# A change to a kernel

A Trainium2 kernel in raw Bass. Each change is traced through the code before it is run; then its result is given, and at the end why.

## The inputs

The reference program's inputs, by name, type and shape:

~~~text
x: float32 [3125, 128]
src: int32 [50000]
dst: int32 [50000]
edge_weight1: float32 [50000, 1]
L1_gnn_W: float32 [128, 128]
L1_gnn_att_src: float32 [4, 32]
L1_gnn_att_dst: float32 [4, 32]
L1_gnn_bias: float32 [128]
L1_gnn_gamma: float32 [128]
L1_gnn_beta: float32 [128]
L2_gnn_W_in: float32 [128, 128]
L2_gnn_b_in: float32 [128]
L2_gnn_Wq: float32 [2, 128, 128]
L2_gnn_bq: float32 [2, 128]
L2_gnn_Wk: float32 [2, 128, 128]
L2_gnn_bk: float32 [2, 128]
L2_gnn_Wv: float32 [2, 128, 128]
L2_gnn_bv: float32 [2, 128]
L2_gnn_We: float32 [2, 1, 128]
L2_gnn_Wskip: float32 [2, 128, 128]
L2_gnn_bskip: float32 [2, 128]
L2_gnn_Wbeta: float32 [2, 384, 1]
L2_gnn_bn_gamma: float32 [2, 128]
L2_gnn_bn_beta: float32 [2, 128]
L3_gnn_Wn: float32 [128, 128]
L3_gnn_bn: float32 [128]
L3_gnn_WQ: float32 [4, 128, 128]
L3_gnn_bQ: float32 [4, 128]
L3_gnn_WK: float32 [4, 128, 128]
L3_gnn_bK: float32 [4, 128]
L3_gnn_WV: float32 [4, 128, 128]
L3_gnn_bV: float32 [4, 128]
L3_gnn_WO: float32 [4, 128, 128]
L3_gnn_bO: float32 [4, 128]
L3_gnn_ln_g: float32 [4, 128]
L3_gnn_ln_b: float32 [4, 128]
L3_gnn_Wout: float32 [128, 128]
L3_gnn_bout: float32 [128]
~~~

## The kernel

This version passes the check below. Parts that the changes do not touch are left out, as marked.

~~~python
from contextlib import ExitStack
import concourse.bass as bass
from concourse import mybir
ALU = mybir.AluOpType
ACT = mybir.ActivationFunctionType
X = mybir.AxisListType.X
F32 = mybir.dt.float32
I32 = mybir.dt.int32
BF16 = mybir.dt.bfloat16
U8 = mybir.dt.uint8
P = 128
D = 128
HEADS = 4
RANKS = 4
RING = 4
RECORDS = 8
GROUP = 5
L1_LAYERS, L2_LAYERS, L3_LAYERS = 1, 2, 4
STEPS = 16
MASKED = 1e30
UNSET = -1e29
# ... lines 22 to 25 left out
RANK_VECTOR_TILES = 12
LN_VECTOR_TILES = 15
class Count:
    def __init__(self, sem, base=0):
        self.sem, self.base, self.n = sem, base, 0
    def did(self, instruction, by=1):
        instruction.then_inc(self.sem, by)
        self.n += by
        return self.n
    def need(self, engine, mark):
        if isinstance(self.base, int) and self.base + mark == 0:
            return
        engine.wait_ge(self.sem, self.base + mark)
def spread(ap, axis, n):
    shape = list(ap.shape)
    return ap.unsqueeze(axis).to_broadcast(shape[:axis] + [n] + shape[axis:])
def program(nc, a, out):
    N = a["x"].shape[0]
    E = a["src"].shape[0]
    T = -(-N // P)
    NP = T * P
    LAST = N - (T - 1) * P
    GROUPS = T // GROUP
# ... lines 49 to 51 left out
    IC = -(-(E // RANKS + T + E // (RANKS * P) + 3 * RECORDS) // P)
    ITEMS = P * IC
    C = D // HEADS
# ... lines 55 to 57 left out
    with ExitStack() as ctx:
        def sb(name, shape, dt=F32):
            return ctx.enter_context(nc.sbuf_tensor(name, shape, dt))
        def sem(name):
            return ctx.enter_context(nc.semaphore(name))
# ... lines 63 to 70 left out
        tables = [nc.dram_tensor(f"table{n}", [NP, w], F32).ap() for n, w in enumerate(row_width)]
        x_all = sb("x_all", [P, T, D])
        h_all = sb("h_all", [P, T, D])
        stage = sb("stage", [P, T * 512])
        acc = sb("acc", [P, T * HEADS * (C + 2)])
        ta = sb("ta", [P, T, D])
        tb = sb("tb", [P, T, D])
        rows = sb("rows", [P, RING, RANKS, 256])
        prod = sb("prod", [P, RANKS, D])
        pv = sb("pv", [P, RING, RANKS, HEADS * (C + 2)])
        slot = sb("slot", [P, RING, SLOT])
        sources = sb("sources", [P, RING, RANKS])
        ident = sb("ident", [P, P])
# ... lines 84 to 89 stand in the diff
        x_id = sb("x_id", [P, T], I32)
        run_max = sb("run_max", [P, T, HEADS])
        qe = sb("qe", [P, T, HEADS])
        s = sb("s", [P, RANKS + 1, HEADS])
        s_w = sb("s_w", [P, RANKS, HEADS])
        mx = sb("mx", [P, HEADS])
# ... lines 96 to 98 left out
        htile = sb("htile", [P, GROUP, D])
        hT = sb("hT", [P, GROUP, D])
        sm = sb("sm", [P, 12, T])
        eps_ln = sb("eps_ln", [P, 1])
        ln_stats = sb("ln_stats", [P, T, 6])
        ln_mv = sb("ln_mv", [P, T, 2])
        left = sb("left", [P, T])
        n_blk = sb("n_blk", [1, 4, T])
        n_blk_i = sb("n_blk_i", [1, 2, T], I32)
# ... lines 108 to 121 left out
        ps = ctx.enter_context(nc.psum_tensor("ps", [P, 8, 512], F32))
# ... lines 123 to 137 left out
        w_in = sb("w_in", [P, 4 * D])
        b_in = sb("b_in", [P, 4 * D])
        w_out = sb("w_out", [P, D])
        v_out = sb("v_out", [P, 3 * D])
# ... lines 142 to 148 left out
        def into_L3(l):
            return into_layer([a[f"L3_gnn_W{k}"][l] for k in ("K", "V", "Q")],
                              [a[f"L3_gnn_b{k}"][l] for k in ("K", "V", "Q")])
# ... lines 152 to 155 left out
        def out_of_L3(l):
            return [(w_out[:, :], a["L3_gnn_WO"][l])] + [
                (v_out[:, k * D:(k + 1) * D], a[f"L3_gnn_{n}"][l].partition_broadcast(P))
                for k, n in enumerate(("bO", "ln_g", "ln_b"))]
        params_in = Count(sem("params_in"))
        loaded = Count(sem("loaded"))
        x_gathered = Count(sem("x_gathered"))
        out_stored = Count(sem("out_stored"))
        stored = Count(sem("stored"))
        scattered = Count(sem("scattered"))
        vector_did = Count(sem("vector_did"))
        scalar_did = Count(sem("scalar_did"))
        tensor_did = Count(sem("tensor_did"))
        pool_did = Count(sem("pool_did"))
        hots_ready, hots_used = sem("hots_ready"), sem("hots_used")
# ... lines 171 to 176 stand in the diff
        scan_gathered = [[sem(f"scan_gathered{j}_{r}") for r in range(RANKS)] for j in range(2)]
        h_copied = sem("h_copied")
        scan_did, scan_free, scan_slots_free = sem("scan_did"), sem("scan_free"), sem("scan_slots_free")
        record_did = sem("record_did")
        sources_loaded = [sem(f"sources_loaded{j}") for j in range(RING)]
        slot_loaded = [sem(f"slot_loaded{j}") for j in range(RING)]
        rows_gathered_in = [[sem(f"rows_gathered{n}_{j}") for j in range(RING)] for n in range(1 + L2_LAYERS + L3_LAYERS)]
        pool_go, sync_go, vector_go, scalar_go = sem("pool_go"), sem("sync_go"), sem("vector_go"), sem("scalar_go")
        step_did = sem("step_did")
        shifted, exp_did, summed, ring_free = sem("shifted"), sem("exp_did"), sem("summed"), sem("ring_free")
        V, A, G, Q = nc.vector, nc.scalar, nc.gpsimd, nc.sync
        def vec_op(ins):
            vector_did.need(V, vector_did.did(ins))
        def act_op(ins):
            scalar_did.need(A, scalar_did.did(ins))
        def tiles(engine, quad):
            word = engine.value_load(tile_row.bitcast(I32)[0:1, bass.ds(quad, 1)], min_val=0, max_val=0x7FFFFFFF)
            return [engine.snap((word >> (8 * j)) & 31).with_bounds(min_val=0, max_val=T - 1) for j in range(4)]
        flat = lambda t3: t3.rearrange("p t d -> p (t d)")
# ... lines 196 to 241 left out
            def _(pool):
                pool_did.did(G.memset(src_e, 0))
                pool_did.did(G.memset(w_e, 0.0))
                pool_did.did(G.memset(dst_e, NULL_KEY))
                pool_did.did(G.iota(iota_i[:, :], [[1, P]], 0, 0))
                pool_did.did(G.iota(part_i[:, :], [[0, 1]], 0, 1))
                pool_did.did(G.memset(onesf[:, :], 1.0))
# ... lines 249 to 263 left out
        with nc.Block() as block:
# ... lines 265 to 279 left out
            def _(pe):
                nc.tensor.matmul(hist, zero_b, zero_b[:, 0:T], start=True, stop=False,
                                 skip_group_check=True).then_inc(hots_used, 2)
                with pe.Fori(0, EC // CHUNK // 2) as q:
                    for b in range(2):
# ... lines 285 to 288 left out
                        mm.then_inc(hots_used, 1)
# ... lines 290 to 292 left out
            def _(pool):
                for k in range(RANKS):
                    pool_did.did(G.tensor_copy(ebs.bitcast(I32)[:, :, k], src_e[:, k:k + EC]))
                    pool_did.did(G.tensor_copy(ebs[:, :, RANKS + k], w_e[:, k:k + EC]))
            @block.sync
            def _(sp):
                pool_did.need(sp, pool_did.n)
                stored.did(sp.dma_start(edge_rows.rearrange("(p e) k -> p (e k)", p=P),
                                        ebs.rearrange("p e k -> p (e k)")), 16)
                stored.need(sp, stored.n)
# ... lines 303 to 311 left out
            def _(pool):
                pool_did.did(G.iota(n_i[:, :], [[P, T]], 0, 1))
            @block.vector
            def _(dve):
                vec_op(V.tensor_copy(cnt, hist))
                pool_did.need(dve, pool_did.n)
                vec_op(V.tensor_copy(n_rev, n_i[:, :]))
                vec_op(V.tensor_scalar(n_rev, n_rev, -1.0, 4095.0, ALU.mult, ALU.add))
                vec_op(V.tensor_scalar(key, cnt, 4095.0, 4096.0, ALU.min, ALU.mult))
                vec_op(V.tensor_tensor(key, key, n_rev, ALU.add))
            @block.tensor
            def _(pe):
                vector_did.need(pe, vector_did.n)
                nc.tensor.matmul(ps[:, 1, 0:T], below[:, :], cnt, start=True, stop=True)
                nc.tensor.matmul(ps[:, 2, 0:T], onesf[:, :], cnt, start=True, stop=True)
                tensor_did.did(nc.tensor.transpose(ps[0:T, 3, 0:P], key, ident[:, :]))
            @block.scalar
            def _(act):
                tensor_did.need(act, tensor_did.n)
                scalar_did.did(A.copy(keyT[:, :], ps[0:T, 3, 0:P]))
            @block.sync
            def _(sp):
                scalar_did.need(sp, scalar_did.n)
                stored.did(sp.dma_start(key_row, keyT[:, :]), 16)
                stored.need(sp, stored.n)
                loaded.did(sp.dma_start(flat(ta[:, :, :]), key_row.rearrange("t p -> (t p)").partition_broadcast(P)), 16)
                loaded.need(sp, loaded.n)
        keys_ready = vector_did.n + 9
        with nc.Block() as block:
            @block.vector
            def _(dve):
# ... lines 343 to 356 left out
                rest = slice(RANK_VECTOR_TILES, T)
# ... lines 358 to 360 left out
            def _(act):
                vector_did.need(act, keys_ready)
                for t in range(RANK_VECTOR_TILES, T):
                    act_op(A.activation(flat(h_all[:, :, :]), flat(ta[:, :, :]), ACT.Sign, bias=sm[:, 5, t:t + 1],
                                        accum_out=pos[:, t:t + 1]))
            @block.gpsimd
            def _(pool):
                for t in range(T):
                    vector_did.need(pool, min(keys_ready + 2 * t + 2, vector_did.n))
                    scattered.did(G.indirect_dma_start(
                        out=ranked, out_offset=bass.IndirectOffsetOnAxis(ap=pos_i[:, t:t + 1], axis=0),
                        in_=rec[:, t, :], in_offset=None), 16)
            @block.sync
            def _(sp):
                scattered.need(sp, scattered.n)
                loaded.did(sp.dma_start(rec[:, :, :], ranked.rearrange("(t p) c -> p t c", p=P)), 16)
                loaded.need(sp, loaded.n)
        def vector_block(*steps):
            with nc.Block() as block:
                @block.vector
                def _(dve):
                    for step in steps:
                        vec_op(step())
# ... lines 384 to 386 left out
                def _(sp):
                    for dst, src in copies:
                        loaded.did(sp.dma_start(dst, src), 16)
                    loaded.need(sp, loaded.n)
# ... lines 391 to 398 left out
            def _(pe):
                tensor_did.did(nc.tensor.transpose(ps[0:T, 0, 0:P], node_deg[:, :], ident[:, :]))
            @block.vector
            def _(dve):
                tensor_did.need(dve, tensor_did.n)
                vec_op(V.tensor_reduce(maxT[:, :], ps[0:T, 0, 0:P], X, ALU.max))
        with nc.Block() as block:
            @block.tensor
            def _(pe):
                tensor_did.did(nc.tensor.transpose(ps[0:1, 1, 0:T], maxT[:, :], ident[0:T, 0:T]))
            @block.vector
            def _(dve):
                tensor_did.need(dve, tensor_did.n)
                row = lambda k: n_blk[:, k, :]
                vec_op(V.tensor_scalar(row(0), ps[0:1, 1, 0:T], float(RANKS - 1), None, ALU.add))
                vec_op(V.tensor_copy(n_blk_i[:, 0, :], row(0)))
                vec_op(V.tensor_scalar(n_blk_i[:, 1, :], n_blk_i[:, 0, :], 2, None, ALU.arith_shift_right))
                vec_op(V.tensor_copy(row(0), n_blk_i[:, 1, :]))
                vec_op(V.tensor_tensor_scan(row(2), onesf[0:1, 0:T], row(0), 0.0, ALU.mult, ALU.add))
                vec_op(V.tensor_tensor(row(1), row(2), row(0), ALU.subtract))
                vec_op(V.memset(row(3), 0.0))
# ... lines 420 to 432 stand in the diff
            @block.gpsimd
            def _(pool):
                pool_did.did(G.iota(item_i[:, :], [[1, IC]], 0, IC))
        with nc.Block() as block:
            @block.tensor
            def _(pe):
                tensor_did.did(nc.tensor.matmul(ps[:, 2, 0:4 * T], onesf[0:1, :], n_blk[:, :, :].rearrange("p k t -> p (k t)"),
                                                start=True, stop=True))
            @block.vector
            def _(dve):
# ... lines 443 to 445 left out
                blocks, before, upto = per_tile[:, 0, :], per_tile[:, 1, :], per_tile[:, 2, :]
# ... lines 447 to 478 left out
            def _(pool):
                for t in range(T):
                    x_gathered.did(G.indirect_dma_start(
                        out=x_all[:, t, :], out_offset=None, in_=a["x"],
                        in_offset=bass.IndirectOffsetOnAxis(ap=x_id[:, t:t + 1], axis=0)), 16)
                x_gathered.need(pool, x_gathered.n)
# ... lines 485 to 495 left out
        def layer_norm(dst, src, relu=False, gamma=None, beta=None, stats_at=None, factors_only=False):
            stats, mean_var, rstd, shift = ln_stats[:, :, :], ln_mv[:, :, :], sm[:, 0, :], sm[:, 1, :]
            with nc.Block() as block:
                @block.vector
                def _(dve):
                    if stats_at is None:
                        for t in range(T):
                            mark = vector_did.did(V.bn_stats(stats[:, t, :], src[:, t, :]))
                        vector_did.need(dve, mark)
                    else:
                        dve.wait_ge(stats_did, stats_at)
                    for t in range(T):
                        mark = vector_did.did(V.bn_aggr(mean_var[:, t, :], stats[:, t, :]))
# ... lines 509 to 532 left out
                def _(act):
# ... lines 534 to 538 left out
                    for t in range(LN_VECTOR_TILES, T):
                        scalar_did.did(A.activation(dst[:, t, :], src[:, t, :], ACT.Relu if relu else ACT.Identity,
                                                    bias=shift[:, t:t + 1], scale=rstd[:, t:t + 1]))
        layer_norm(None, x_all[:, :, :], factors_only=True)
        TW = row_width[0]
        table_rows = stage[:, 0:T * TW].rearrange("p (t d) -> p t d", d=TW)
        y2_all = sb("y2_all", [P, T])
        index_of = sb("index_of", [P, RECORDS], I32)
        record = sb("record", [P, RECORDS, SLOT])
        with nc.Block() as block:
# ... lines 549 to 560 stand in the diff
                    sp.sem_inc(record_stored[j], 16)
        with nc.Block() as block:
            @block.scalar
            def _(act):
                for t in range(T):
                    scalar_did.did(A.activation(h_all[:, t, :], x_all[:, t, :], ACT.Relu, bias=sm[:, 1, t:t + 1],
# ... lines 567 to 575 left out
            def _(dve):
                vec_op(V.memset(table_rows[:, :, D + 1:TW], 0.0))
                n = dve.value_load(counts[0:1, 1:2], min_val=1, max_val=ITEMS // RECORDS - 2)
                with dve.Fori(0, n) as q:
                    tile_of = tiles(dve, q * 2) + tiles(dve, q * 2 + 1)
                    for j in range(RECORDS):
# ... lines 582 to 586 left out
                        rest = left[:, bass.ds(t, 1)]
# ... lines 588 to 595 left out
            def _(pool):
                n = pool.value_load(counts[0:1, 1:2], min_val=1, max_val=ITEMS // RECORDS - 2)
                with pool.Fori(0, n) as q:
                    for j in range(RECORDS):
                        pool.wait_ge(record_did, q * (5 * RECORDS) + (5 * j + 2))
                        pool.sem_inc(pool_go, 1)
                        G.indirect_dma_start(
                            out=record[:, j, 0:2 * RANKS], out_offset=None, in_=edge_rows,
                            in_offset=bass.IndirectOffsetOnAxis(ap=index_of[:, j:j + 1], axis=0)
                        ).then_inc(record_gathered[j], 16)
            @block.sync
            def _(sp):
# ... lines 608 to 614 left out
                for j in range(RECORDS):
                    sp.wait_ge(record_stored[j], n * 16 + 16)
                    sp.sem_inc(sync_go, 1)
        projections, groups_added = [0], [0]
        ln_flat = ln_stats[:, :, :].rearrange("p t k -> p (t k)")
        def project(src, weight, bias, dst_of, cols, table=None, width=0, afterwards=(), plus=None,
                    dst=None, stats=False):
            added = groups_added[0]
            groups_added[0] += GROUPS if plus is not None else 0
            base = projections[0] * T
            projections[0] += 1
            with nc.Block() as block:
                @block.scalar
                def _(act):
                    with act.Fori(0, T // GROUP) as q:
                        A.copy(htile[:, :, :].rearrange("p k d -> p (k d)"),
                               src[:, bass.ds(q * (GROUP * D), GROUP * D)]).then_inc(staged_tile, 1)
                        act.wait_ge(transposed, q + (base // GROUP + 1))
                        act.wait_ge(projected, q * GROUP + (base + 1))
                        hT_flat = hT[:, :, :].rearrange("p k d -> p (k d)")
                        A.copy(hT_flat[:, 0:4 * D], ps[:, 5, :])
                        A.copy(hT_flat[:, 4 * D:GROUP * D], ps[:, 6, 0:D]).then_inc(turned, 1)
                @block.tensor
                def _(pe):
                    with pe.Fori(0, T // GROUP) as q:
                        pe.wait_ge(staged_tile, q + (base // GROUP + 1))
                        for k in range(GROUP):
                            mm = nc.tensor.transpose(ps[:, 5 + k // 4, (k % 4) * D:(k % 4) * D + D], htile[:, k, :], ident[:, :])
                        mm.then_inc(transposed, 1)
                        pe.wait_ge(turned, q + (base // GROUP + 1))
                        for k in range(GROUP):
                            pe.wait_ge(evacuated, q * GROUP + (base + k + 1))
# ... lines 647 to 649 left out
                def _(dve):
                    with dve.Fori(0, T // GROUP) as q:
                        for k in range(GROUP):
                            dve.wait_ge(projected, q * GROUP + (base + k + 2))
# ... lines 654 to 659 left out
                        if plus is not None:
                            group = bass.ds(q * (GROUP * D), GROUP * D)
                            dve.wait_ge(evacuated, q * GROUP + (base + 2 * GROUP))
                            V.tensor_tensor(plus[:, group], plus[:, group], dst[:, group], ALU.add).then_inc(group_added, 1)
                            if stats:
                                dve.wait_ge(group_added, q + (added + 1))
                                for k in range(GROUP):
                                    V.bn_stats(ln_flat[:, bass.ds(q * (GROUP * 6) + k * 6, 6)],
                                               plus[:, bass.ds(q * (GROUP * D) + k * D, D)]).then_inc(stats_did, 1)
                    for n, step in enumerate(afterwards):
                        if n == 0:
                            dve.wait_ge(evacuated, base + GROUP + T)
# ... lines 672 to 682 left out
                elif table is not None:
                    @block.gpsimd
                    def _(pool):
                        for t in range(T):
                            pool.wait_ge(evacuated, base + GROUP + t + 1)
                            scattered.did(G.indirect_dma_start(
                                out=table, out_offset=bass.IndirectOffsetOnAxis(ap=node_id[:, t:t + 1], axis=0),
                                in_=stage[:, t * width:t * width + table.shape[1]], in_offset=None), 16)
                        scattered.need(pool, scattered.n)
        def scatter(table, width, meanwhile=()):
            with nc.Block() as block:
                @block.vector
                def _(dve):
                    for step in meanwhile:
                        vec_op(step())
                @block.gpsimd
                def _(pool):
                    for t in range(T):
                        scattered.did(G.indirect_dma_start(
                            out=table, out_offset=bass.IndirectOffsetOnAxis(ap=node_id[:, t:t + 1], axis=0),
                            in_=stage[:, t * width:t * width + table.shape[1]], in_offset=None), 16)
                    scattered.need(pool, scattered.n)
# ... lines 705 to 726 left out
        STEP = MESSAGES + RANKS * 26
        scatter(tables[0], TW, (lambda: V.memset(u_all, 0.0), lambda: V.memset(state[:, :], 0.0)))
        with nc.Block() as block:
            @block.sync
            def _(sp):
                n = sp.value_load(counts[0:1, 2:3], min_val=2, max_val=ITEMS // 2 - 1)
                with sp.Fori(0, n) as q:
                    for j in range(2):
                        sp.wait_ge(scan_slots_free, q * 2 + (j + 1))
                        sp.sem_inc(sync_go, 1)
# ... lines 737 to 741 left out
            def _(pool):
                n = pool.value_load(counts[0:1, 2:3], min_val=2, max_val=ITEMS // 2 - 1)
                with pool.Fori(0, n) as q:
                    for j in range(2):
                        pool.wait_ge(scan_slots_in[j], q * (16 * GROUP) + 16 * GROUP)
                        for r in range(RANKS):
                            pool.wait_ge(scan_free, q * (2 * RANKS) + (j * RANKS + r + 1))
                            pool.sem_inc(pool_go, 1)
# ... lines 750 to 765 left out
            def _(dve):
# ... lines 767 to 769 left out
                class Messages:
                    def __init__(self, j, pair, g):
                        self.j, self.pair, self.part = j, pair, 0
                        self.y2 = spread(y2_all[:, bass.ds(g * GROUP, GROUP)], 1, RANKS)
                    def next(self, did):
# ... lines 775 to 828 left out
                        elif part == 13:
                            V.memset(e_t3[:, 0, 0:1], 0.0).then_inc(scan_slots_free, 1)
                        self.mark = did.n
                def totals(j, g, base, ahead):
# ... lines 833 to 843 left out
                    dve.wait_ge(scan_did, base)
                    m_u, m_st, m_t2 = 0, 0, 0
                    for r in range(RANKS):
# ... lines 847 to 901 left out
                        V.memset(r_hu[:, 0:1], 0.0).then_inc(scan_free, 1)
# ... lines 903 to 918 left out
                with dve.Fori(0, n) as q:
                    base = dve.snap(q * (2 * STEP) + (ready + STEP))
# ... lines 921 to 933 left out
            def _(dve):
                vec_op(V.tensor_tensor(ta[:, :, :], total_v, h_all[:, :, :], ALU.mult))
                vec_op(V.tensor_reduce(k5, ta[:, :, :], X, ALU.add))
                vec_op(V.tensor_scalar(k4, node_deg[:, :], 1.0, None, ALU.max))
                vec_op(V.reciprocal(k4, k4))
            @block.scalar
            def _(act):
                for t in range(T):
                    scalar_did.did(A.activation(tb[:, t, :], total_v[:, t, :], ACT.Square, accum_out=k6[:, t:t + 1]))
                scalar_did.need(act, scalar_did.n)
                scalar_did.did(A.activation(nrm, k6, ACT.Sqrt))
# ... lines 945 to 964 left out
            def _(act):
                scalar_did.did(A.activation(k1, k1, ACT.Ln))
# ... lines 967 to 974 left out
            def _(act):
                scalar_did.did(A.activation(k1, k1, ACT.Tanh))
        vector_block(
# ... lines 978 to 990 left out
            lambda: V.tensor_tensor(k5, k5, k1, ALU.mult),
            lambda: V.tensor_scalar(k2, y2_all[:, :], -1.0, 1.0, ALU.mult, ALU.add),
            lambda: V.tensor_tensor(k2, k2, k1, ALU.mult),
            lambda: V.tensor_tensor(k2, k2, ratio, ALU.mult),
            lambda: V.tensor_tensor(ta[:, :, :], h_all[:, :, :], spread(k5, 2, D), ALU.mult),
            lambda: V.tensor_tensor(x_all[:, :, :], x_all[:, :, :], ta[:, :, :], ALU.add),
# ... lines 997 to 1003 stand in the diff
            Ch = D // heads
            extra = 2 if kind == "weighted" else 1
            W = heads * (Ch + extra)
# ... lines 1007 to 1012 stand in the diff
                    for dst, src in loads:
                        params_in.did(sp.dma_start(dst, src), 16)
                    n = sp.value_load(counts[0:1, 0:1], min_val=2, max_val=ITEMS // RING - 2)
                    before = sp.snap(n * phase)
                    steps_before = sp.snap(n * (phase * RING * STEPS) + (phase * STEPS + 1))
                    with sp.Fori(0, n) as q:
                        for j in range(RING):
                            item = slots[bass.ds(q * RING + j, 1), :, :].rearrange("o p k -> p (o k)")
                            sp.wait_ge(step_did, steps_before + q * (RING * STEPS) + (j * STEPS + 1))
                            sp.dma_start(sources[:, j, :], item[:, 0:RANKS]).then_inc(sources_loaded[j], 16)
                            sp.wait_ge(ring_free, before * RING + q * RING + (j + 1))
                            sp.dma_start(slot[:, j, RANKS:3 * RANKS], item[:, RANKS:3 * RANKS]).then_inc(slot_loaded[j], 16)
                    params_in.need(sp, params_in.n)
                @block.gpsimd
# ... lines 1027 to 1033 stand in the diff
                            pool.sem_inc(pool_go, 1)
                            for r in range(RANKS):
                                G.indirect_dma_start(
# ... lines 1037 to 1063 stand in the diff
                    before = dve.snap(n * phase)
                    steps_before = dve.snap(n * (phase * RING * STEPS) + ((phase + RING) * STEPS + 1))
                    def scale_sums(did, t, j):
                        sums = acc[:, bass.ds(t * (HEADS * (C + 2)), W)].rearrange("p (h c) -> p h c", h=heads)
                        return did.did(V.tensor_tensor(sums, sums, spread(alpha[:, j, 0:heads], 2, Ch + extra), ALU.mult))
                    def add_item(did, t, j, scaled, last=False):
                        sums = acc[:, bass.ds(t * (HEADS * (C + 2)), W)]
                        did.need(dve, scaled)
                        did.did(V.tensor_tensor(sums, sums, ps[:, j % 2, 0:W], ALU.add), by=STEPS - did.n if last else 1)
                    def step(quad, k, t, t_old=None):
                        first = t_old is None
                        did = Count(step_did, dve.snap(steps_before + quad * (RING * STEPS) + k * STEPS))
                        number = dve.snap(before * RING + quad * RING)
                        def op(ins):
                            did.need(dve, did.did(ins))
                        SM, S, NM = s[:, :, 0:heads], s[:, 0:RANKS, 0:heads], new_max[:, 0:heads]
                        state_m = run_max[:, :, :].rearrange("p t h -> p (t h)")[:, bass.ds(t * HEADS, heads)]
                        row = rows[:, k, :, :]
                        dve.wait_ge(step_did, did.base)
                        dve.wait_ge(rows_gathered[k], quad * (16 * RANKS) + 16 * RANKS)
                        dve.wait_ge(slot_loaded[k], (before + quad) * 16 + 16)
# ... lines 1085 to 1111 left out
                        V.tensor_tensor(dif[:, k, :, 0:heads], SM, spread(NM, 1, RANKS + 1), ALU.subtract).then_inc(shifted, 1)
                        did.did(V.tensor_tensor(state_m, NM, NM, ALU.max))
                        if not first:
                            dve.wait_ge(summed, number + k)
# ... lines 1116 to 1122 left out
                                        spread(out4[:, :, :, Ch], 3, Ch), ALU.mult).then_inc(ring_free, 1)
                        if not first:
                            add_item(did, t_old, (k - 1) % RING, scaled, last=True)
                        else:
                            V.memset(mx[:, 0:1], 0.0).then_inc(step_did, STEPS - did.n)
                    here = tiles(dve, 0)
# ... lines 1129 to 1140 stand in the diff
                    dve.wait_ge(summed, dve.snap((before + n) * RING))
                    add_item(did, t, RING - 1, scale_sums(did, t, RING - 1))
                    did.need(dve, did.n)
                    V.memset(mx[:, 0:1], 0.0).then_inc(step_did, STEPS - did.n)
        heads_of = lambda t3: t3.rearrange("p t (h c) -> p t h c", h=HEADS)
        def sums_of(heads, extra):
            Ch = D // heads
            view = acc[:, :].rearrange("p (t w) -> p t w", t=T)[:, :, 0:heads * (Ch + extra)]
            return view.rearrange("p t (h c) -> p t h c", h=heads)
        def add_to_x(what):
            vector_block(lambda: V.tensor_tensor(x_all[:, :, :], x_all[:, :, :], what, ALU.add))
        clear_sums = (lambda: V.memset(acc[:, :], 0.0),
                      lambda: V.memset(run_max[:, :, :], UNSET))
        def node_sum(src):
            with nc.Block() as block:
                @block.tensor
                def _(pe):
                    nc.tensor.matmul(ps[:, 0, 0:D], valid[:, :], src[:, T - 1, :], start=True, stop=False)
                    with pe.Fori(0, GROUPS - 1) as q:
                        for k in range(GROUP):
                            nc.tensor.matmul(ps[:, 0, 0:D], onesf[:, :], flat(src)[:, bass.ds(q * (GROUP * D) + k * D, D)],
                                             start=False, stop=False)
# ... lines 1163 to 1168 stand in the diff
        hw = table_rows[:, :, 0:D]
        a_src = table_rows[:, :, D:TW]
        sums = sums_of(HEADS, 1)
        vector_block(
            lambda: V.tensor_tensor(ta[:, :, :], hw, spread(vec["att_src"][:, :], 1, T), ALU.mult),
            lambda: V.tensor_reduce(a_src, heads_of(ta[:, :, :]), X, ALU.add))
        scatter(tables[1], TW, (
            lambda: V.tensor_tensor(ta[:, :, :], hw, spread(vec["att_dst"][:, :], 1, T), ALU.mult),
# ... lines 1177 to 1193 left out
        a_tile = lambda t: flat(ta[:, :, :])[:, bass.ds(t * D, D)]
# ... lines 1195 to 1197 left out
        sums = sums_of(HEADS, 2)
        for l in range(L2_LAYERS):
# ... lines 1200 to 1206 left out
            project(flat(h_all[:, :, :]), w_in[:, :], b_in[:, :],
                    lambda t: stage[:, bass.ds(t * W2, W2)], W2, table=tables[2 + l], width=W2,
                    afterwards=clear_sums + (
# ... lines 1210 to 1229 left out
                def _(act):
                    scalar_did.did(A.activation(gate, gate, ACT.Exp, scale=-1.0))
# ... lines 1232 to 1245 left out
                def _(act):
                    scalar_did.did(A.activation(col[:, 3, :], ps[:, 0, 0:D], ACT.Sqrt, bias=eps_ln[:, 0:1], scale=1.0 / N))
            vector_block(
                lambda: V.reciprocal(col[:, 3, :], col[:, 3, :]),
                lambda: V.tensor_tensor(col[:, 3, :], col[:, 3, :], v_gate[:, l, 3 * D:4 * D], ALU.mult),
                lambda: V.tensor_tensor(ta[:, :, :], ta[:, :, :], spread(col[:, 3, :], 1, T), ALU.mult),
                lambda: V.tensor_tensor(ta[:, :, :], ta[:, :, :], spread(v_gate[:, l, 4 * D:5 * D], 1, T), ALU.add),
                lambda: V.scalar_tensor_tensor(out=h_all[:, :, :], in0=ta[:, :, :], scalar=0.0, in1=h_all[:, :, :],
                                               op0=ALU.max, op1=ALU.add))
# ... lines 1255 to 1276 stand in the diff
    f"L2_gnn_{n}" for n in ("W_in", "b_in", "Wq", "bq", "Wk", "bk", "Wv", "bv", "We", "Wskip", "bskip", "Wbeta",
                            "bn_gamma", "bn_beta")] + [
    f"L3_gnn_{n}" for n in ("Wn", "bn", "WQ", "bQ", "WK", "bK", "WV", "bV", "WO", "bO", "ln_g", "ln_b", "Wout", "bout")]
def kernel(**inputs):
    import numpy as _np
    import concourse.bacc as _bacc
# ... lines 1283 to 1290 left out
    shape = tuple(inputs["x"].shape)
# ... lines 1292 to 1295 left out
~~~

## The check

Each version is built for the chip and then run in the instruction-level simulator with its race detector on. The run must end, and the outputs must be finite and agree with the reference within bounds. A version can fail by a data race, a semaphore race, a deadlock, NaN or inf, wrong values, a read of memory that it has not written, or a refusal by the build. The simulator fills memory that was never written with NaN and refuses most reads of bytes that still belong to an earlier tile. The race detector takes semaphore waits and drains, with what follows from them, as order. Queue order serves between TensorE's matmuls and transposes, except in the row-tile case below; on another engine it does not order a compute instruction's write after an earlier compute instruction's read, whatever the distance. It also counts as data races, when nothing orders them, two engines on one PSUM bank and 32-partition quadrant, reads included; two matmuls from different row tiles of one tiling mode into one bank and quadrant; and two Pool instructions in which different Q7 cores both read or both write the same 16 partitions, the cores being counted from each operand's start partition. A wait on an engine's compute instruction covers its earlier compute instructions. Most reads of SBUF or PSUM bytes last written under another tensor's name are refused, padding included.

## Change 1, to the kernel above

~~~diff
--- before.py
+++ after.py
@@ -84,6 +84,7 @@
         onesf = sb("onesf", [P, P])
         tile_row = sb("tile_row", [1, ITEMS], U8)
         counts = sb("counts", [1, 4], I32)
+        quads = sb("quads", [1, GROUPS + 1], I32)
         node_id = sb("node_id", [P, T], I32)
         node_start = sb("node_start", [P, T])
         node_deg = sb("node_deg", [P, T])
@@ -171,6 +172,7 @@
         transposed, turned, staged_tile = sem("transposed"), sem("turned"), sem("staged_tile")
         projected, evacuated, group_added = sem("projected"), sem("evacuated"), sem("group_added")
         stats_did = sem("stats_did")
+        finish_vector, finish_scalar, finish_tensor = sem("finish_vector"), sem("finish_scalar"), sem("finish_tensor")
         record_stored = [sem(f"record_stored{j}") for j in range(RECORDS)]
         record_gathered = [sem(f"record_gathered{j}") for j in range(RECORDS)]
         scan_slots_in = [sem(f"scan_slots_in{j}") for j in range(2)]
@@ -420,13 +422,17 @@
                 vec_op(V.tensor_reduce(n_blk[:, 3, 0:GROUPS], row(0).rearrange("p (g k) -> p g k", k=GROUP), X, ALU.max))
                 vec_op(V.tensor_tensor_scan(n_blk[:, 3, GROUPS:2 * GROUPS], onesf[0:1, 0:GROUPS],
                                             n_blk[:, 3, 0:GROUPS], 0.0, ALU.mult, ALU.add))
-                vec_op(V.tensor_copy(n_blk_i[:, 0, 0:1], n_blk[:, 2, T - 1:T]))
-                vec_op(V.tensor_scalar(n_blk_i[:, 0, 1:2], n_blk[:, 2, T - 1:T], float(RING - 1), None, ALU.add))
+                vec_op(V.tensor_copy(n_blk_i[:, 0, 0:GROUPS], row(2).rearrange("p (g k) -> p g k", k=GROUP)[:, :, GROUP - 1]))
+                vec_op(V.tensor_scalar(quads[:, 1:GROUPS + 1], n_blk_i[:, 0, 0:GROUPS], 2, None, ALU.arith_shift_right))
+                vec_op(V.tensor_scalar(quads[:, 1:GROUPS + 1], quads[:, 1:GROUPS + 1], 1.0, None, ALU.add))
+                vec_op(V.memset(quads[:, 0:1], 1))
+                for g in range(GROUPS):
+                    vec_op(V.scalar_tensor_tensor(out=quads[:, g + 1:g + 2], in0=quads[:, g:g + 1], scalar=1.0,
+                                                  in1=quads[:, g + 1:g + 2], op0=ALU.add, op1=ALU.max))
+                vec_op(V.tensor_copy(counts[:, 0:1], quads[:, GROUPS:GROUPS + 1]))
+                vec_op(V.tensor_scalar(n_blk_i[:, 0, 0:1], counts[:, 0:1], 1.0, None, ALU.add))
                 vec_op(V.tensor_scalar(n_blk_i[:, 0, 2:3], n_blk[:, 3, 2 * GROUPS - 1:2 * GROUPS], 1.0, None, ALU.add))
-                vec_op(V.tensor_scalar(counts[:, 0:1], n_blk_i[:, 0, 1:2], 2, None, ALU.arith_shift_right))
-                vec_op(V.tensor_scalar(counts[:, 1:2], n_blk_i[:, 0, 0:1], 3, None, ALU.arith_shift_right))
-                vec_op(V.tensor_scalar(counts[:, 0:1], counts[:, 0:1], 2.0, None, ALU.max))
-                vec_op(V.tensor_scalar(counts[:, 1:2], counts[:, 1:2], 1.0, None, ALU.add))
+                vec_op(V.tensor_scalar(counts[:, 1:2], n_blk_i[:, 0, 0:1], 1, None, ALU.arith_shift_right))
                 vec_op(V.tensor_scalar(counts[:, 2:3], n_blk_i[:, 0, 2:3], 1, None, ALU.arith_shift_right))
                 vec_op(V.tensor_scalar(counts[:, 2:3], counts[:, 2:3], 2.0, None, ALU.max))
                 vec_op(V.tensor_scalar(counts[:, 3:4], counts[:, 2:3], -1.0, None, ALU.add))
@@ -549,12 +555,16 @@
             @block.vector
             def _(dve):
                 for first, credit in ((record_did, 1), (scan_did, 1), (step_did, RING * STEPS + 1), (ring_free, RING),
-                                      (scan_free, 2 * RANKS), (scan_slots_free, 2)):
+                                      (scan_free, 2 * RANKS), (scan_slots_free, 2), (finish_vector, 1)):
                     V.sem_inc(first, credit)
             @block.tensor
             def _(pe):
                 nc.tensor.sem_inc(evacuated, GROUP)
                 nc.tensor.sem_inc(projected, 1)
+                nc.tensor.sem_inc(finish_tensor, 1)
+            @block.scalar
+            def _(act):
+                A.sem_inc(finish_scalar, 1)
             @block.sync
             def _(sp):
                 for j in range(RECORDS):
@@ -997,7 +1007,7 @@
             lambda: V.tensor_tensor(ta[:, :, :], total_v, spread(k2, 2, D), ALU.mult),
             lambda: V.tensor_tensor(x_all[:, :, :], x_all[:, :, :], ta[:, :, :], ALU.add))
         phase_no = [0]
-        def attention(table, width, heads, kind, loads, att_dst=None):
+        def attention(table, width, heads, kind, loads, att_dst=None, finish=None):
             phase = phase_no[0]
             phase_no[0] += 1
             rows_gathered = rows_gathered_in[phase]
@@ -1007,6 +1017,19 @@
             value0 = 0 if kind == "added" else D
             scale = 1.0 if kind == "added" else float(Ch) ** -0.5
             q_col = 2 * D
+            def over_quads(engine, n, quad, end, first=0):
+                if finish is None:
+                    with engine.Fori(first, n) as q:
+                        quad(q)
+                    return
+                if first == 0:
+                    quad(0)
+                with engine.Fori(0, GROUPS) as g:
+                    low = engine.value_load(quads[0:1, bass.ds(g, 1)], min_val=1, max_val=ITEMS // RING - 3)
+                    high = engine.value_load(quads[0:1, bass.ds(g + 1, 1)], min_val=2, max_val=ITEMS // RING - 2)
+                    with engine.Fori(low, high) as q:
+                        quad(q)
+                    end(g, high)
             with nc.Block() as block:
                 @block.sync
                 def _(sp):
@@ -1027,7 +1050,7 @@
                 def _(pool):
                     n = pool.value_load(counts[0:1, 0:1], min_val=2, max_val=ITEMS // RING - 2)
                     before = pool.snap(n * phase)
-                    with pool.Fori(0, n) as q:
+                    def quad(q):
                         for j in range(RING):
                             pool.wait_ge(sources_loaded[j], before * 16 + q * 16 + 16)
                             pool.wait_ge(ring_free, before * RING + q * RING + (j + 1))
@@ -1037,27 +1060,35 @@
                                     out=rows[:, j, r, 0:table.shape[1]], out_offset=None, in_=table,
                                     in_offset=bass.IndirectOffsetOnAxis(ap=sources[:, j, r:r + 1].bitcast(I32), axis=0)
                                 ).then_inc(rows_gathered[j], 16)
+                    with pool.Fori(0, n) as q:
+                        quad(q)
+                    if finish is not None:
+                        for g in range(GROUPS):
+                            finish.scatter(pool, g)
+                        finish.wait_scattered(pool)
                 @block.scalar
                 def _(act):
                     n = act.value_load(counts[0:1, 0:1], min_val=2, max_val=ITEMS // RING - 2)
                     before = act.snap(n * phase)
-                    with act.Fori(0, n) as q:
+                    def quad(q):
                         for j in range(RING):
                             act.wait_ge(shifted, before * RING + q * RING + (j + 1))
                             weights = pv[:, j, :, 0:W].rearrange("p r (h c) -> p r h c", h=heads)[:, :, :, Ch]
                             A.activation(weights, dif[:, j, 0:RANKS, 0:heads], ACT.Exp)
                             A.activation(alpha[:, j, 0:heads], dif[:, j, RANKS, 0:heads], ACT.Exp).then_inc(exp_did, 1)
+                    over_quads(act, n, quad, lambda g, high: finish.scalar(g))
                 @block.tensor
                 def _(pe):
                     n = pe.value_load(counts[0:1, 0:1], min_val=2, max_val=ITEMS // RING - 2)
                     before = pe.snap(n * phase)
-                    with pe.Fori(0, n) as q:
+                    def quad(q):
                         for j in range(RING):
                             pe.wait_ge(ring_free, before * RING + q * RING + (RING + j + 1))
                             for r in range(RANKS):
                                 mm = nc.tensor.matmul(ps[:, j % 2, 0:W], ident[:, :], pv[:, j, r, 0:W],
                                                       start=(r == 0), stop=(r == RANKS - 1))
                             mm.then_inc(summed, 1)
+                    over_quads(pe, n, quad, lambda g, high: finish.tensor(g))
                 @block.vector
                 def _(dve):
                     n = dve.value_load(counts[0:1, 0:1], min_val=2, max_val=ITEMS // RING - 2)
@@ -1129,12 +1160,16 @@
                     step(0, 0, here[0])
                     for k in range(1, RING):
                         step(0, k, here[k], here[k - 1])
-                    with dve.Fori(1, n) as q:
+                    def quad(q):
                         t_before = tiles(dve, q - 1)[RING - 1]
                         here = tiles(dve, q)
                         step(q, 0, here[0], t_before)
                         for k in range(1, RING):
                             step(q, k, here[k], here[k - 1])
+                    def end(g, high):
+                        dve.wait_ge(step_did, dve.snap(steps_before + high * (RING * STEPS)))
+                        finish.vector(g)
+                    over_quads(dve, n, quad, end, first=1)
                     did = Count(step_did, dve.snap(steps_before + n * (RING * STEPS)))
                     t = tiles(dve, n - 1)[RING - 1]
                     dve.wait_ge(step_did, did.base)
@@ -1163,6 +1198,120 @@
                     for t in range(T - GROUP, T - 1):
                         mm = nc.tensor.matmul(ps[:, 0, 0:D], onesf[:, :], src[:, t, :], start=False, stop=(t == T - 2))
                     tensor_did.did(mm)
+        zero_col = sb("zero_col", [P, 1])
+        group_x = sb("group_x", [P, GROUP, D])
+        finished = [0]
+        class Finish:
+            VECTOR, SCALAR, TENSOR = 34, 4, 8
+            def __init__(self, width, table, sums_flat, mark):
+                self.width, self.table, self.mark = width, table, mark
+                self.base, self.last = finished[0], table is None
+                finished[0] += GROUPS
+                self.scattered_before = scattered.n
+            def starts(self, engine, g):
+                return [engine.snap(g * n + (self.base * n + 1)) if not isinstance(g, int) else (g + self.base) * n + 1
+                        for n in (self.VECTOR, self.SCALAR, self.TENSOR)]
+            def vector(self, g):
+                dve = nc.vector
+                v0, s0, t0 = self.starts(dve, g)
+                did = Count(finish_vector, v0)
+                W = HEADS * (C + 2)
+                group_sums = acc[:, bass.ds(g * (GROUP * W), GROUP * W)]
+                rest = group_sums.rearrange("p (k w) -> p k w", k=GROUP)
+                h_group = flat(h_all[:, :, :])[:, bass.ds(g * (GROUP * D), GROUP * D)].rearrange("p (k d) -> p k d", k=GROUP)
+                den, rstd, shift = sm[:, 0, 0:GROUP], sm[:, 1, 0:GROUP], sm[:, 2, 0:GROUP]
+                def op(ins):
+                    did.need(dve, did.did(ins))
+                dve.wait_ge(finish_vector, v0)
+                params_in.need(dve, self.mark)
+                op(V.tensor_scalar(den, rest[:, :, D], 1e-30, None, ALU.max))
+                op(V.reciprocal(den, den))
+                op(V.tensor_tensor(htile[:, :, :], rest[:, :, 0:D], spread(den, 2, D), ALU.mult))
+                dve.wait_ge(finish_tensor, t0 + 2)
+                did.did(V.tensor_tensor(group_x[:, 0:4, :], ps[:, 2, :].rearrange("p (k d) -> p k d", d=D),
+                                        spread(v_out[:, 0:D], 1, 4), ALU.add))
+                op(V.tensor_tensor(group_x[:, 4, :], ps[:, 3, 0:D], v_out[:, 0:D], ALU.add))
+                op(V.tensor_tensor(group_x[:, :, :], group_x[:, :, :], h_group, ALU.add))
+                for k in range(GROUP):
+                    did.did(V.bn_stats(ln_stats[:, k, :], group_x[:, k, :]))
+                did.need(dve, did.n)
+                V.sem_inc(vector_go, 1)
+                for k in range(GROUP):
+                    did.did(V.bn_aggr(ln_mv[:, k, :], ln_stats[:, k, :]))
+                dve.wait_ge(finish_scalar, s0 + 2)
+                op(V.reciprocal(rstd, rstd))
+                op(V.scalar_tensor_tensor(out=shift, in0=ln_mv[:, 0:GROUP, 0], scalar=-1.0, in1=rstd, op0=ALU.mult, op1=ALU.mult))
+                for k in range(GROUP):
+                    did.did(V.tensor_scalar(group_x[:, k, :], group_x[:, k, :], rstd[:, k:k + 1], shift[:, k:k + 1],
+                                            ALU.mult, ALU.add))
+                did.need(dve, did.n)
+                op(V.tensor_tensor(group_x[:, :, :], group_x[:, :, :], spread(v_out[:, D:2 * D], 1, GROUP), ALU.mult))
+                op(V.tensor_tensor(htile[:, :, :], group_x[:, :, :], spread(v_out[:, 2 * D:3 * D], 1, GROUP), ALU.add))
+                assert did.n == 25
+                if not self.last:
+                    did.did(V.tensor_scalar(group_sums, zero_col[:, 0:1].to_broadcast([P, GROUP * W]), 0.0, None, ALU.add))
+                    did.did(V.tensor_scalar(run_max[:, :, :].rearrange("p t h -> p (t h)")[:, bass.ds(g * (GROUP * HEADS), GROUP * HEADS)],
+                                            zero_col[:, 0:1].to_broadcast([P, GROUP * HEADS]), UNSET, None, ALU.add))
+                    for k in range(GROUP):
+                        dve.wait_ge(finish_tensor, t0 + (4 + k))
+                        did.did(V.tensor_tensor(stage[:, bass.ds(g * (GROUP * self.width) + k * self.width, self.width)],
+                                                ps[:, self.BANKS[k], 0:self.width], b_in[:, 0:self.width], ALU.add))
+                dve.wait_ge(finish_scalar, s0 + 3)
+                did.did(V.memset(den[:, 0:1], 0.0), by=self.VECTOR - did.n)
+            BANKS = (2, 3, 4, 7, 5)
+            def scalar(self, g):
+                act = nc.scalar
+                v0, s0, t0 = self.starts(act, g)
+                hT_flat = hT[:, :, :].rearrange("p k d -> p (k d)")
+                def turn(inc):
+                    A.copy(hT_flat[:, 0:4 * D], ps[:, 5, :])
+                    A.copy(hT_flat[:, 4 * D:GROUP * D], ps[:, 6, 0:D]).then_inc(finish_scalar, inc)
+                act.wait_ge(finish_tensor, t0 + 1)
+                turn(1)
+                act.wait_ge(finish_vector, v0 + 16)
+                A.activation(sm[:, 1, 0:GROUP], ln_mv[:, 0:GROUP, 1], ACT.Sqrt, bias=eps_ln[:, 0:1]).then_inc(finish_scalar, 1)
+                act.wait_ge(finish_vector, v0 + 25)
+                act.sem_inc(scalar_go, 1)
+                A.copy(flat(h_all[:, :, :])[:, bass.ds(g * (GROUP * D), GROUP * D)], htile[:, :, :].rearrange("p k d -> p (k d)")
+                       ).then_inc(finish_scalar, 1 if not self.last else 2)
+                if not self.last:
+                    act.wait_ge(finish_tensor, t0 + 3)
+                    turn(1)
+            def tensor(self, g):
+                pe = nc.tensor
+                v0, s0, t0 = self.starts(pe, g)
+                def transposes():
+                    for k in range(GROUP):
+                        mm = nc.tensor.transpose(ps[:, 5 + k // 4, (k % 4) * D:(k % 4) * D + D], htile[:, k, :], ident[:, :])
+                    mm.then_inc(finish_tensor, 1)
+                params_in.need(pe, self.mark)
+                pe.wait_ge(finish_vector, v0 + 3)
+                transposes()
+                pe.wait_ge(finish_scalar, s0 + 1)
+                for k in range(GROUP):
+                    mm = nc.tensor.matmul(ps[:, 2 + k // 4, (k % 4) * D:(k % 4) * D + D], hT[:, k, :], w_out[:, :],
+                                          start=True, stop=True)
+                mm.then_inc(finish_tensor, 1 if not self.last else self.TENSOR - 1)
+                if not self.last:
+                    pe.wait_ge(finish_vector, v0 + 25)
+                    transposes()
+                    pe.wait_ge(finish_scalar, s0 + 4)
+                    for k in range(GROUP):
+                        nc.tensor.matmul(ps[:, self.BANKS[k], 0:self.width], hT[:, k, :], w_in[:, 0:self.width],
+                                         start=True, stop=True).then_inc(finish_tensor, 1)
+            def scatter(self, pool, g):
+                if self.last:
+                    return
+                v0, s0, t0 = self.starts(pool, g)
+                for k in range(GROUP):
+                    t = g * GROUP + k
+                    pool.wait_ge(finish_vector, v0 + 27 + k + 1)
+                    scattered.did(G.indirect_dma_start(
+                        out=self.table, out_offset=bass.IndirectOffsetOnAxis(ap=node_id[:, t:t + 1], axis=0),
+                        in_=stage[:, t * self.width:t * self.width + self.table.shape[1]], in_offset=None), 16)
+            def wait_scattered(self, pool):
+                if not self.last:
+                    scattered.need(pool, scattered.n)
         layer_norm(h_all[:, :, :], x_all[:, :, :], relu=True)
         project(flat(h_all[:, :, :]), w["L1"][:, :], None, lambda t: stage[:, bass.ds(t * TW, D)], D)
         att_d = sb("att_d", [P, T, HEADS])
@@ -1255,22 +1404,16 @@
         add_to_x(h_all[:, :, :])
         layer_norm(h_all[:, :, :], x_all[:, :, :], relu=True)
         project(flat(h_all[:, :, :]), w["Wn"][:, :], vec["bn"][:, :], h_tile, D)
-        sums = sums_of(1, 1)
+        W3 = 3 * D
+        first_table = 2 + L2_LAYERS
+        project(flat(h_all[:, :, :]), w_in[:, 0:W3], b_in[:, 0:W3], lambda t: stage[:, bass.ds(t * W3, W3)], W3,
+                table=tables[first_table], width=W3,
+                afterwards=clear_sums + (lambda: V.memset(zero_col[:, :], 0.0),))
         for l in range(L3_LAYERS):
-            W3 = 3 * D
-            n_table = 2 + L2_LAYERS + l
-            project(flat(h_all[:, :, :]), w_in[:, 0:3 * D], b_in[:, 0:3 * D],
-                    lambda t: stage[:, bass.ds(t * W3, W3)], W3, table=tables[n_table], width=W3,
-                    afterwards=clear_sums)
-            attention(tables[n_table], W3, 1, "plain", out_of_L3(l) + (into_L3(l + 1) if l + 1 < L3_LAYERS else []))
-            vector_block(
-                lambda: V.tensor_scalar(sm[:, 0, :], sums[:, :, 0, D], 1e-30, None, ALU.max),
-                lambda: V.reciprocal(sm[:, 0, :], sm[:, 0, :]),
-                lambda: V.tensor_tensor(ta[:, :, :], sums[:, :, 0, 0:D], spread(sm[:, 0, :], 2, D), ALU.mult))
-            project(flat(ta[:, :, :]), w_out[:, :], v_out[:, 0:D], a_tile, D,
-                    plus=flat(h_all[:, :, :]), dst=flat(ta[:, :, :]), stats=True)
-            layer_norm(h_all[:, :, :], h_all[:, :, :], gamma=v_out[:, D:2 * D], beta=v_out[:, 2 * D:3 * D],
-                       stats_at=(l + 1) * T)
+            last = l + 1 == L3_LAYERS
+            loads = out_of_L3(l) + ([] if last else into_L3(l + 1))
+            end = Finish(W3, None if last else tables[first_table + l + 1], None, params_in.n + 16 * len(loads))
+            attention(tables[first_table + l], W3, 1, "plain", loads, finish=end)
         project(flat(h_all[:, :, :]), w["Wout"][:, :], vec["bout"][:, :], a_tile, D, table=out,
                 plus=flat(x_all[:, :, :]), dst=flat(ta[:, :, :]))
 _INS = ["x", "src", "dst", "edge_weight1"] + [f"L1_gnn_{n}" for n in ("W", "att_src", "att_dst", "bias", "gamma", "beta")] + [
~~~

### Trace

1. Hunks in order.
   - `quads` [1, GROUPS+1] I32 is added.
   - Semaphores `finish_vector`, `finish_scalar` and `finish_tensor` are added.
   - The count block is rewritten; `counts[0]` is now `quads[GROUPS]`.
   - Credits of 1 are added for the three new semaphores.
   - `attention` gains `finish` and `over_quads`. The Pool, Scalar, Tensor and Vector loops become `quad` bodies, and Vector gains `end`.
   - `zero_col`, `group_x` and class `Finish` are added. `Finish` touches `htile`, `hT`, `sm`, `ln_stats`, `ln_mv`, `stage`, `acc`, `run_max`, `h_all` and PSUM banks 2, 3, 4, 5, 6, 7.
   - The L3 loop loses its per-layer project, vector_block and layer_norm.

2. Counts. With U the blocks up to the end of group g, `quads[g+1] = max(quads[g]+1, (U>>2)+1)` and `quads[0]=1`. For U=10, high=3, so quads 0..2 cover items 0..11. A step adds the previous item, so items 0..10 are in `acc` when `end` runs, and group g needs only 0..9. For U=12, high=4 and items 0..14 are added. Every inner loop has at least one trip, and the last high equals n. `counts[1]=(n+1)>>1` octets cover 4n items: n=3 gives 2 octets, 16 items. The extra quads are padding. The ITEMS margin cannot be summed fully, but the growth is at most a quad or the per-group minimum.

3. Does each engine run the same quads? Scalar and Tensor run `quad(0)` and then 1..n-1 in groups. Vector runs quad 0 by hand and then uses `first=1`. SP and Pool run 0..n-1. All agree.

4. Vector marks. The credit is 1 and v0 = 34·(g+base)+1, so k increments give v0+k.
   - den 1, reciprocal 2, `htile` 3, adds 4 to 6, bn_stats 7 to 11, bn_aggr 12 to 16.
   - reciprocal 17, shift 18, normalise 19 to 23, gamma 24, beta 25, matching `assert did.n == 25`.
   - Resets 26 and 27, stage 28 to 32, and the memset raises the count to 34.
   
   The last layer's memset adds 9, also reaching 34. Pool waits for v0+28+k, which is exactly stage write k.

5. Tensor and Scalar marks. Tensor: transposes t0+1, output matmuls t0+2, transposes t0+3, projections t0+4..t0+8. In the last layer, 1+7=8. Scalar: turn s0+1, Sqrt s0+2, copy s0+3, turn s0+4; the last layer's copy adds 2. All totals match 34, 4 and 8. The chain V3→PE1→A1→PE2→V16→A2→V25→A3, PE3→A4→PE4..8→V32 has no cycle. Pool scatters only after its gathers, so no Vector wait depends on them.

6. PSUM. Do Tensor writes meet readers? Banks 5 and 6 are rewritten by the second transposes after v0+25, which follows s0+2 and thus the first turn. Bank 5's projection follows s0+4, so the second turn is done. Banks 2 and 3 are rewritten after v0+25, past the Vector reads at 4 and 5. The next group's transposes wait for its v0+3, past every stage read. Banks 0 and 1 stay with the step sums. The PSUM page of the Trainium skill says `first_mm` clears written bits over the whole bank but not the data; each matmul here is its own group in disjoint columns, so no sum is lost.

7. Buffers between groups. `htile` write 3 follows the earlier Tensor read through t0+4.. and the Scalar copy through s0+3. `hT` is rewritten only after a Tensor increment later than its reads. `ln_mv` is read by Sqrt before s0+2, and bn_aggr reaches shift through that same wait. `h_all` is read at 6 and written after v0+25. `zero_col` is written in `afterwards` of the first L3 project, before any read; `group_x` is written at 4 and 5 before 6. These close.

8. Parameters. `mark = params_in.n + 16*len(loads)` is taken before `attention` issues the same loads. Vector and Tensor wait for this full total, so `w_out`, `v_out`, `w_in` and `b_in` have landed. Layer 0's `w_in` was used by the earlier project in an earlier block.

9. Does stage or table reuse disturb later quads? Q columns of group g in `stage` are overwritten only after the wait `steps_before + high * (RING * STEPS)`; later real items use later groups. Tables are picked by layer index, `first_table + l` for the gathers and `first_table + l + 1` for the scatters, so the gathers and scatters address different tensors. The padding tile's values contribute zero weight under the mask: UNSET -1e29 against -1e30 gives exp of a large negative.

10. Vector epilogue. After the last `end`, it waits for `step_did` base and `summed`, both reached before reset 26, then `scale_sums` reads and writes `acc` of the last item's tile. Is reset 26 ordered with it? Later Vector waits are on finish_tensor t0+4..8 and finish_scalar s0+3, whose chains include only v0+25. No printed wait covers 26 of the final group. The final item 4n-1 is at or past U, hence padding, so the answer rests on its tile number, in left-out lines. If that tile lies in an earlier group, the next group's `dve.wait_ge(finish_vector, v0)` covers its reset. If it lies in the last group, at least six Vector instructions separate the write and the read with no wait; the VectorE page says one intervening op removed staleness on the chip, but that is a measurement, not a detector order.

11. Legality. The resets read a broadcast SBUF column; the stage adds have one PSUM input; Pool does not touch PSUM. Added space is about 2.6 KiB per partition, which is small.

12. Weighing. The marks, banks and buffers are consistent. The riskiest access is the epilogue's `scale_sums` after reset 26. A race there needs the padding tile to lie in the last group, which the printed lines do not establish; for an earlier group the wait on `v0` closes it. The forecast leans to a pass, with a data race as the main alternative.

Verdict before the run: it passes the check (chance of passing: 57 in 100).

### Result

The version failed with a data race.

~~~text
RaceCondition: Single-core race (core 0)
READ(acc) without proper synchronization with prior op WRITE(acc) which is DVE instruction #10838, but this READ is only synchronized with DVE instructions through #10837.
Prior Instruction I-10255 : DVE TensorScalarPtr wait:S[finish_vector]>=R[DVE_tmp_10252] out=[dt.float32@acc_set:R[DVE_tmp_10189][[3400, 128], [1, 680]]] in=[dt.float32@zero_col_set:[[1, 128], [0, 680]], 0] op0=AluOpType.add reverse0=False op1=AluOpType.bypass reverse1=False apply_transpose=False is_tensor_scalar_addr=False is_scalar_tensor_tensor=False is_tensor_tensor_scan=False negate_second_output=False  update:S[finish_vector]++1
Current Instruction I-10344 : DVE TensorTensor out=[dt.float32@acc_set:R[DVE_tmp_10353][[3400, 128], [1, 129]]] in=[dt.float32@acc_set:R[DVE_tmp_10353][[3400, 128], [1, 129]], dt.float32@alpha_set+12:[[16, 128], [1, 1], [0, 129]]] op=AluOpType.mult  update:S[step_did]++1
~~~

## Trying a fix

Step 10 found it: `WRITE(acc)`, DVE #10838 with `update:S[finish_vector]++1`, is reset 26, and the `READ(acc)` is the epilogue's `scale_sums`, synchronized only through #10837. A completion wait after the resets must close each group; `Finish.vector` can supply it before its memset.

~~~diff
--- before.py
+++ after.py
@@ -1258,4 +1258,5 @@
                                                 ps[:, self.BANKS[k], 0:self.width], b_in[:, 0:self.width], ALU.add))
                 dve.wait_ge(finish_scalar, s0 + 3)
+                did.need(dve, did.n)
                 did.did(V.memset(den[:, 0:1], 0.0), by=self.VECTOR - did.n)
             BANKS = (2, 3, 4, 7, 5)
~~~

In layers that reset, the new wait is for `v0 + 32`, which counts resets 26 and 27 and the stage writes before the epilogue starts. In the last layer it is for `v0 + 25`, already reached. No increment or total changes, and Vector alone raises `finish_vector`, so no cycle arises. The last item is padding, so scaling the cleared sums should leave zero. A later fault that the race hid remains the main risk. Chance of passing: 84 in 100.

The patched version passed the check.

The run confirms that the wait removes the race; the patched version was not run on a chip. It cures the fault. "must close each group" is too strong: only the last group's reset in a resetting layer lacked cover, so one wait before the epilogue would do. In the earlier groups the added wait orders more than this fault needs, and in the last layer it adds no order. "should leave zero" rests on left-out lines: `alpha` must be finite there, and the masked weights behind the sum that `add_item` then adds must be zero.

## Why change 1 failed

The deciding rule comes from the check: between compute instructions off TensorE, the race detector takes only semaphore waits and drains, with what follows from them, as order, so one VectorE instruction does not order a later one. Before the change, `clear_sums` reset `acc` in the `afterwards` of the next layer's `project`, a block that began after the epilogue's block had ended, so no reset stood between the quads and the epilogue's read. Change 1 puts the last group's reset there, with no wait that covers it.

On a chip, probably only the checker objects (not run). The VectorE page measured stale reads between consecutive instructions, and none with one between; here seven intervene: count 27, five `stage` adds, one `memset`.

The trace in hindsight. Step 10 reached the exact pair and left it open on the padding item's tile. Step 12 then discounted it, because that tile might lie in an earlier group. The lines that set the tile are left out, but the report settles the place: the next group's opening wait covers every earlier reset, so only a tile of the last group can raise this race. An access with a run-time address and no wait that covers the reset deserved the higher weight.

Smaller points: step 11's added space is 2560 + 4 + 24 = 2588 bytes, about 2.5 KiB, not 2.6. Step 9's zero padding weight rests on masking lines that are left out; the patched version still runs the epilogue on that item and passed. The marks 34, 4 and 8 of steps 4 and 5 stand on recount, and the patched version leaves them unchanged.

To carry over. When a per-group finish that resets a buffer is moved inside a loop, check each access left after the loop for a wait that covers the last group's reset, since only the earlier groups are covered by the next group's opening wait.
